# Fused two-layer graph kernel in raw Bass: GAT attention, then degree-normalised diffusion plus cosine attention, with the adjacency kept on chip as uint8

A Trainium2 kernel in raw Bass, reviewed for correctness before it was run.

## The reference

~~~python
import numpy as np
import jax
import jax.numpy as jnp
def _softmax(x, axis=-1):
    return jax.nn.softmax(x, axis=axis)
def _gelu(x):
    return jax.nn.gelu(x, approximate=True)
def _silu(x):
    return jax.nn.silu(x)
def _sigmoid(x):
    return jax.nn.sigmoid(x)
def _layernorm(x, axis=-1, eps=1e-05):
    m = jnp.mean(x, axis=axis, keepdims=True)
    v = jnp.var(x, axis=axis, keepdims=True)
    return (x - m) / jnp.sqrt(v + eps)
def _scatter_add(tgt, idx, src, axis=0):
    return tgt.at[idx].add(src)
def _segment_sum(src, seg, n):
    return jax.ops.segment_sum(src, seg, n)
kernel_name = 'mk_adj_preln_d2_adj_r2_3a23d5'
def setup_inputs(seed: int=0):
    np.random.seed(seed)
    _w = jnp.asarray
    def _rec_inputs():
        import jax
        import jax.numpy as jnp
        _gk = jax.random.key(seed)
        x = -0.000929 + 1 * jax.random.normal(jax.random.fold_in(_gk, 1), (4096, 128), jnp.float32)
        _a = jax.random.bernoulli(jax.random.fold_in(_gk, 2), 0.00390625, (4096, 4096))
        _a = jnp.logical_or(_a, jnp.eye(4096, dtype=bool))
        _af = _a.astype(jnp.float32)
        adj = _af
        return (x, adj)
    x, adj = _rec_inputs()
    def _L0_gnn_setup():
        import jax, jax.numpy as jnp
        import numpy as np
        N, DIN, DOUT = (4096, 128, 128)
        NEG = -9000000000000000.0
        ALPHA = 0.2
        key = jax.random.key(seed)
        kx, ka, kw, ks, kr = jax.random.split(key, 5)
        X = jax.random.normal(kx, (N, DIN), dtype=jnp.float32)
        A = (jax.random.uniform(ka, (N, N)) < 0.01).astype(jnp.float32)
        A = A.at[jnp.arange(N), jnp.arange(N)].set(1.0)
        lim_w = float(np.sqrt(6.0 / (DIN + DOUT)))
        W = jax.random.uniform(kw, (DOUT, DIN), jnp.float32, -lim_w, lim_w)
        b = jnp.zeros((DOUT,), jnp.float32)
        lim_a = float(np.sqrt(6.0 / (DOUT + 1)))
        a_s = jax.random.uniform(ks, (DOUT, 1), jnp.float32, -lim_a, lim_a)
        a_r = jax.random.uniform(kr, (DOUT, 1), jnp.float32, -lim_a, lim_a)
        return {'X': X, 'A': A, 'W': W, 'b': b, 'a_s': a_s, 'a_r': a_r}
    _L0_gnn_all = _L0_gnn_setup()
    _L0_gnn_in = {k: v for k, v in _L0_gnn_all.items() if k in ('W', 'b', 'a_s', 'a_r')}
    del _L0_gnn_all
    def _L1_gnn_setup():
        import jax, jax.numpy as jnp
        import numpy as np
        N, D = (4096, 128)
        EDGE_PROB = 0.005
        COS_EPS = 1e-08
        key = jax.random.key(seed)
        kx, ka = jax.random.split(key)
        x = jax.random.normal(kx, (N, D), dtype=jnp.float32)
        adj = (jax.random.uniform(ka, (N, N)) < EDGE_PROB).astype(jnp.float32)
        return {'t': jnp.float32(0.0), 'x': x, 'adj': adj, 'alpha': jnp.float32(0.5), 'beta': jnp.float32(1.0)}
    _L1_gnn_all = _L1_gnn_setup()
    _L1_gnn_in = {k: v for k, v in _L1_gnn_all.items() if k in ('t', 'alpha', 'beta')}
    del _L1_gnn_all
    return {'x': x, 'adj': adj, 'L0_gnn_W': _L0_gnn_in['W'], 'L0_gnn_b': _L0_gnn_in['b'], 'L0_gnn_a_s': _L0_gnn_in['a_s'], 'L0_gnn_a_r': _L0_gnn_in['a_r'], 'L1_gnn_t': _L1_gnn_in['t'], 'L1_gnn_alpha': _L1_gnn_in['alpha'], 'L1_gnn_beta': _L1_gnn_in['beta']}
def reference(x, adj, L0_gnn_W, L0_gnn_b, L0_gnn_a_s, L0_gnn_a_r, L1_gnn_t, L1_gnn_alpha, L1_gnn_beta):
    import jax
    import jax.numpy as jnp
    def _L0_gnn_ref(X, A, W, b, a_s, a_r):
        import jax, jax.numpy as jnp
        import numpy as np
        N, DIN, DOUT = (4096, 128, 128)
        NEG = -9000000000000000.0
        ALPHA = 0.2
        H = X @ W.T + b
        s = H @ a_s
        r = H @ a_r
        e = jax.nn.leaky_relu(A * s + A * r.T, negative_slope=ALPHA)
        masked = jnp.where(A > 0, e, NEG)
        att = jax.nn.softmax(masked, axis=1)
        H_out = att @ H
        return H_out
    def _L1_gnn_ref(t, x, adj, alpha, beta):
        import jax, jax.numpy as jnp
        import numpy as np
        N, D = (4096, 128)
        EDGE_PROB = 0.005
        COS_EPS = 1e-08
        deg = jnp.clip(adj.sum(axis=1), 1.0)
        dis = deg ** (-0.5)
        adj_norm = dis[:, None] * adj * dis[None, :]
        diffusion = adj_norm @ x - x
        norms = jnp.maximum(jnp.linalg.norm(x, axis=-1), COS_EPS)
        sim = x @ x.T / (norms[:, None] * norms[None, :])
        attn = jax.nn.softmax(beta * sim * adj, axis=1)
        attn = jax.lax.stop_gradient(attn)
        return diffusion + jax.nn.sigmoid(alpha) * (attn @ x - x)
    h = jnp.maximum(_layernorm(x, axis=-1), 0.0)
    x = x + _L0_gnn_ref(h, adj, L0_gnn_W, L0_gnn_b, L0_gnn_a_s, L0_gnn_a_r)
    h = jnp.maximum(_layernorm(x, axis=-1), 0.0)
    x = x + _L1_gnn_ref(L1_gnn_t, h, adj, L1_gnn_alpha, L1_gnn_beta)
    return x
_drawn_inputs = setup_inputs
def setup_inputs(seed=0):
    import zlib
    import numpy as np
    out = dict(_drawn_inputs(seed))
    spreads = {'L0_gnn_b': (0.0, 0.1)}
    factors = {}
    for name, (base, spread) in spreads.items():
        noise = np.random.default_rng([zlib.crc32(name.encode()), seed]).standard_normal(out[name].shape)
        drawn = base * np.exp(spread * noise) if base else spread * noise
        out[name] = jnp.asarray(drawn.astype(out[name].dtype))
    for name, factor in factors.items():
        out[name] = (out[name] * factor).astype(out[name].dtype)
    return out
~~~

## The kernel

A first version; none has passed the check yet.

The kernel runs both pre-norm layers over 4096 nodes in one launch. It streams the transposed adjacency once and keeps it in SBUF as uint8. The GAT softmax is factored into `max(vj, c_i)` times per-node factors, and node degrees are summed on TensorE from bf16 pairs of adjacency tiles during the same pass. The second layer uses hi/lo fp16 splits for the diffusion and similarity matmuls, and a softmax that treats non-edges as the constant `exp(-|beta|)`. Five hand-written engine streams are ordered by semaphores, and the large buffers are reused between phases.

~~~python
from contextlib import ExitStack
import concourse.bass as bass
from concourse import mybir
ALU = mybir.AluOpType
ACT = mybir.ActivationFunctionType
F32 = mybir.dt.float32
F16 = mybir.dt.float16
BF16 = mybir.dt.bfloat16
U8 = mybir.dt.uint8
AX = mybir.AxisListType
P = 128
SLOPE = 0.2
LN_EPS = 1e-5
COS_EPS = 1e-8
HN_SCALE = 256.0
DH_SCALE = 1024.0
def gat_then_cosine_diffusion(nc, x, adjT, W, WT, a_s_cols, a_r, a_s, b_rows, b_cols, alpha, beta, out):
    N, D = x.shape
    T = N // P
    CW = 1024
    C = N // CW
    R = CW // P
    A = D + 1
    BK = 3
    NT = C * T
    SLOTS = 4
    ASLOTS = 4
    assert D == P and N == C * CW
    def bank(r):
        return r // BK, (r % BK) * A
    BANKS = [(k, min(BK, R - BK * k)) for k in range((R + BK - 1) // BK)]
    with ExitStack() as ctx:
        def sb(name, shape, dt=F32):
            return ctx.enter_context(nc.sbuf_tensor(name, shape, dt))
        def sem(name):
            return ctx.enter_context(nc.semaphore(name))
        adj8 = sb("adj8", [P, NT, CW], U8)
        stage = sb("stage", [P, SLOTS, CW])
        cbuf = sb("cbuf", [P, T * A])
        gbuf = sb("gbuf", [P, T, A])
        res = sb("res", [P, T, D])
        wt = sb("wt", [P, 2, CW])
        ident = sb("ident", [P, P])
        ones = sb("ones", [P, P])
        pair = sb("pair", [P, CW], BF16)
        ones16 = sb("ones16", [P, 2], BF16)
        zeros = sb("zeros", [P, P], F16)
        tot = sb("tot", [P, A])
        bst = sb("bst", [P, R, 6])
        mv = sb("mv", [P, T, 2])
        rin = sb("rin", [P, T])
        rout = sb("rout", [P, T])
        half = sb("half", [P, T])
        dis = sb("dis", [P, T])
        disd = sb("disd", [P, T])
        vj = sb("vj", [P, T])
        gj = sb("gj", [P, T])
        rden = sb("rden", [P, R])
        sc = sb("sc", [P, 24])
        (C_RMAX, C_RTOP, C_M8R, C_M2R, C_MBS, C_BAS, C_EMA, C_SIG, C_MSIG, C_BETA, C_ALPHA,
         C_BSC, C_NB, C_E0, C_AS, C_T) = range(16)
        def col(k):
            return sc[:, k:k + 1]
        cb = cbuf[:, 0:N]
        h1a = cbuf[:, :].rearrange("p (t a) -> p t a", a=A)
        h1 = h1a[:, :, 0:D]
        late = adj8[:, NT - T:NT, :].rearrange("p n i -> p (n i)").bitcast(F32)
        h0 = late[:, 0:T * D].rearrange("p (t d) -> p t d", d=D)
        h0T = late[:, T * D:2 * T * D]
        LATE = NT - T - 4
        wk = adj8[:, LATE:NT - T, :].rearrange("p n i -> p (n i)").bitcast(F32)
        w_sb, as_sb, bc_sb = wk[:, 0:128], wk[:, 128:256], wk[:, 256:384]
        ar_as = wk[:, 384:386]
        brow = wk[:, 386:386 + A]
        wtr = wk[:, 520:520 + A]
        ws_sb = wk[:, 652:652 + P]
        hn = stage[:, :, :].rearrange("p s i -> p (s i)").rearrange("p (t d) -> p t d", d=D)
        dh = stage[:, :, :].rearrange("p s i -> p (s i)").bitcast(F16).rearrange("p (t k d) -> p t k d", k=2, d=D)
        a16 = wt[:, :, :].rearrange("p s i -> p (s i)").bitcast(BF16).rearrange("p (s i) -> p s i", s=ASLOTS)
        hnT = gbuf[:, :, :].rearrange("p t a -> p (t a)")[:, 0:N].bitcast(F16).rearrange("p (k i) -> p k i", k=2)
        fin = stage[:, 2:4, :].rearrange("p s i -> p (s i)")[:, 0:R * A].rearrange("p (r a) -> p r a", a=A)
        ps = ctx.enter_context(nc.psum_tensor("ps", [P, 8, 512], F32))
        zb = ps[:, 0:4, :]
        acc = ps[:, 4:7, :]
        misc = ps[:, 7, :]
        def area(k):
            return zb[:, 2 * k:2 * k + 2, :].rearrange("p b i -> p (b i)")
        def accs(k, n):
            return acc[:, k, 0:n * A].rearrange("p (r a) -> p r a", a=A)
        x_loaded = [sem(f"x_loaded{q}") for q in range(C)]
        w_loaded = sem("w_loaded")
        stage_loaded = [sem(f"stage_loaded{s}") for s in range(SLOTS)]
        adj_kept = sem("adj_kept")
        consts_ready = sem("consts_ready")
        rsqrt_asked = sem("rsqrt_asked")
        rsqrt_done = sem("rsqrt_done")
        dve_step = sem("dve_step")
        act_step = sem("act_step")
        wprod_ready = sem("wprod_ready")
        wprod_kept = sem("wprod_kept")
        h0_ready = sem("h0_ready")
        h0T_psum = sem("h0T_psum")
        h0T_ready = sem("h0T_ready")
        H_psum = sem("H_psum")
        H_kept = sem("H_kept")
        s_psum = sem("s_psum")
        s_kept = sem("s_kept")
        rmax_part = sem("rmax_part")
        rmax_row = sem("rmax_row")
        rmax_one = sem("rmax_one")
        rmax_all = sem("rmax_all")
        shift_ready = sem("shift_ready")
        vg_ready = sem("vg_ready")
        c_raw = sem("c_raw")
        scal_ready = sem("scal_ready")
        g_ready = sem("g_ready")
        p_ready = sem("p_ready")
        p_used = sem("p_used")
        rden_ready = sem("rden_ready")
        acc_free = sem("acc_free")
        hn_ready = sem("hn_ready")
        hnT_psum = sem("hnT_psum")
        hnT_hi = sem("hnT_hi")
        hnT_lo = sem("hnT_lo")
        tot_psum = sem("tot_psum")
        dtmp_ready = sem("dtmp_ready")
        dh_hi = sem("dh_hi")
        dh_lo = sem("dh_lo")
        pair_ready = sem("pair_ready")
        pair_used = sem("pair_used")
        a16_ready = sem("a16_ready")
        a16_used = sem("a16_used")
        d_free = sem("d_free")
        d_low = sem("d_low")
        z_ready = sem("z_ready")
        q_ready = sem("q_ready")
        y_ready = sem("y_ready")
        y_used = sem("y_used")
        fin_ready = sem("fin_ready")
        out_ready = sem("out_ready")
        stored = sem("stored")
        xt = x.rearrange("(t p) d -> p t d", p=P)
        ot = out.rearrange("(t p) d -> p t d", p=P)
        at = adjT.rearrange("(t p) (c i) -> c t p i", p=P, i=CW)
        block = ctx.enter_context(nc.Block())
        @block.sync
        def _(sp):
            def load(c, g, waits):
                for s in range(SLOTS):
                    if waits:
                        sp.wait_ge(adj_kept, c * T + g * SLOTS + s - (SLOTS - 1))
                    sp.dma_start(stage[:, s, :], at[c, g * SLOTS + s]).then_inc(stage_loaded[s], 16)
            load(0, 0, False)
            with sp.Fori(1, T // SLOTS) as g:
                load(0, g, True)
            with sp.Fori(1, C) as c:
                with sp.Fori(0, T // SLOTS) as g:
                    load(c, g, True)
            for c in range(C):
                sp.wait_ge(out_ready, c + 1)
                sp.dma_start(ot[:, c * R:(c + 1) * R, :], res[:, c * R:(c + 1) * R, :]).then_inc(stored, 16)
            sp.wait_ge(stored, 16 * C)
        @block.gpsimd
        def _(pool):
            pool.memset(ident[:, :], 0.0).then_inc(consts_ready, 1)
            pool.memset(ones[:, :], 1.0).then_inc(consts_ready, 1)
            pool.memset(half[:, :], -0.5).then_inc(consts_ready, 1)
            pool.memset(ones16[:, :], 1.0).then_inc(consts_ready, 1)
            pool.memset(zeros[:, :], 0.0).then_inc(consts_ready, 1)
            pool.wait_ge(consts_ready, 5)
            pool.affine_select(out=ident[:, :], in_=ident[:, :], compare_op=ALU.not_equal, fill=1.0, base=0,
                               pattern=[[-1, P]], channel_multiplier=1).then_inc(consts_ready, 1)
            done = 0
            for norm in ("ln0", "ln1"):
                for q in range(C):
                    pool.wait_ge(rsqrt_asked, done + 1)
                    w = slice(q * R, (q + 1) * R)
                    nc.gpsimd.tensor_tensor(rout[:, w], rin[:, w], half[:, w], ALU.pow).then_inc(rsqrt_done, 1)
                    done += 1
            pool.wait_ge(rsqrt_asked, done + 1)
            nc.gpsimd.tensor_tensor(dis[:, :], rin[:, :], half[:, :], ALU.pow).then_inc(rsqrt_done, 1)
            pool.wait_ge(rsqrt_asked, done + 2)
            nc.gpsimd.tensor_tensor(rout[:, :], rin[:, :], half[:, :], ALU.pow).then_inc(rsqrt_done, 1)
        @block.scalar
        def _(act):
            for q in range(C):
                act.dma_start(res[:, q * R:(q + 1) * R, :], xt[:, q * R:(q + 1) * R, :]).then_inc(x_loaded[q], 16)
                if q == 0:
                    act.dma_start(w_sb, W).then_inc(w_loaded, 16)
                    act.dma_start(wtr[:, 0:D], WT).then_inc(w_loaded, 16)
                    act.dma_start(as_sb, a_s_cols).then_inc(w_loaded, 16)
                    act.dma_start(bc_sb, b_cols).then_inc(w_loaded, 16)
                    act.dma_start(brow[:, 0:D], b_rows).then_inc(w_loaded, 16)
                    act.dma_start(ar_as[:, 0:1], a_r).then_inc(w_loaded, 16)
                    act.dma_start(ar_as[:, 1:2], a_s).then_inc(w_loaded, 16)
                    act.dma_start(col(C_ALPHA), alpha).then_inc(w_loaded, 16)
                    act.dma_start(col(C_BETA), beta).then_inc(w_loaded, 16)
            act.wait_ge(wprod_ready, 1)
            nc.scalar.activation(ws_sb, misc[:, 0:P], ACT.Copy).then_inc(wprod_kept, 1)
            nc.scalar.activation(wtr[:, D:A], misc[:, 128:129], ACT.Copy).then_inc(wprod_kept, 1)
            nc.scalar.activation(brow[:, D:A], misc[:, 130:131], ACT.Copy).then_inc(wprod_kept, 1)
            nc.scalar.activation(col(C_BAS), misc[:, 131:132], ACT.Copy).then_inc(wprod_kept, 1)
            for q in range(C):
                w = slice(q * CW, (q + 1) * CW)
                act.wait_ge(h0T_psum, q + 1)
                nc.scalar.activation(h0T[:, w], area(q % 2), ACT.Copy).then_inc(h0T_ready, 1)
                act.wait_ge(s_psum, q + 1)
                nc.scalar.activation(cb[:, w], area(q % 2), ACT.Copy).then_inc(s_kept, 1)
            act.wait_ge(w_loaded, 16 * 9)
            nc.scalar.activation(col(C_EMA), col(C_ALPHA), ACT.Exp, scale=-1.0).then_inc(scal_ready, 1)
            act.wait_ge(shift_ready, 1)
            nc.scalar.activation(vj[:, :], gbuf[:, :, D], ACT.Exp, bias=col(C_M8R), scale=1 - SLOPE).then_inc(vg_ready, 1)
            nc.scalar.activation(gj[:, :], gbuf[:, :, D], ACT.Exp, bias=col(C_M2R), scale=SLOPE).then_inc(vg_ready, 1)
            act.wait_ge(s_kept, C)
            for q in range(C):
                w = slice(q * CW, (q + 1) * CW)
                nc.scalar.activation(cb[:, w], cb[:, w], ACT.Exp, bias=col(C_MBS), scale=-(1 - SLOPE)).then_inc(c_raw, 1)
            nc.scalar.activation(col(C_E0), col(C_NB), ACT.Exp).then_inc(scal_ready, 1)
            def keep(g):
                for s in range(SLOTS):
                    act.wait_ge(stage_loaded[s], 16 * g + 16)
                    nc.scalar.activation(adj8[:, g * SLOTS + s, :], stage[:, s, :],
                                         ACT.Copy).then_inc(adj_kept, 1)
            with act.Fori(0, LATE // SLOTS) as g:
                keep(g)
            act.wait_ge(g_ready, 1)
            with act.Fori(LATE // SLOTS, NT // SLOTS) as g:
                keep(g)
            for q in range(C):
                act.wait_ge(hnT_psum, q + 1)
                nc.scalar.activation(hnT[:, 0, q * CW:(q + 1) * CW], area(q % 2), ACT.Copy).then_inc(hnT_hi, 1)
            for q in range(C):
                act.wait_ge(dtmp_ready, q + 1)
                nc.scalar.activation(dh[:, q * R:(q + 1) * R, 0, :],
                                     wt[:, q % 2, :].rearrange("p (t d) -> p t d", d=D),
                                     ACT.Copy).then_inc(dh_hi, 1)
            act.wait_ge(a16_used, NT)
            def weight(n, par, waits):
                act.wait_ge(z_ready, n + 1)
                if waits:
                    act.wait_ge(y_ready, n - 1)
                nc.scalar.activation(stage[:, par, :], area(par), ACT.Exp, bias=col(C_NB),
                                     scale=col(C_BSC)).then_inc(q_ready, 1)
            weight(0, 0, False)
            weight(1, 1, False)
            with act.Fori(1, NT // 2) as k:
                weight(2 * k, 0, True)
                weight(2 * k + 1, 1, True)
        @block.tensor
        def _(pe):
            pe.wait_ge(w_loaded, 16 * 9)
            pe.matmul(misc[:, 0:P], w_sb, as_sb, start=True, stop=True)
            pe.matmul(misc[:, 128:129], w_sb, ar_as[:, 0:1], start=True, stop=True)
            pe.matmul(misc[:, 130:132], bc_sb, ar_as, start=True, stop=True).then_inc(wprod_ready, 1)
            pe.wait_ge(consts_ready, 6)
            for q in range(C):
                pe.wait_ge(h0_ready, q + 1)
                if q >= 2:
                    pe.wait_ge(s_kept, q - 1)
                for t in range(R):
                    mm = pe.transpose(area(q % 2)[:, t * P:(t + 1) * P], h0[:, q * R + t, :], ident[:, :])
                mm.then_inc(h0T_psum, 1)
                pe.wait_ge(h0T_ready, q + 1)
                if q == 0:
                    pe.wait_ge(wprod_kept, 4)
                if q >= 1:
                    pe.wait_ge(H_kept, q)
                for t in range(R):
                    k, o = bank(t)
                    mm = pe.matmul(acc[:, k, o:o + A], h0T[:, (q * R + t) * P:(q * R + t + 1) * P], wtr,
                                   start=True, stop=True)
                mm.then_inc(H_psum, 1)
                for f in range(CW // 512):
                    mm = pe.matmul(zb[:, 2 * (q % 2) + f, :], ws_sb,
                                   h0T[:, q * CW + f * 512:q * CW + (f + 1) * 512], start=True, stop=True)
                mm.then_inc(s_psum, 1)
            pe.wait_ge(rmax_part, 1)
            pe.transpose(misc[0:1, 256:256 + P], col(C_RMAX), ident[:, :]).then_inc(rmax_row, 1)
            pe.wait_ge(rmax_one, 1)
            pe.matmul(misc[:, 400:401], ones[0:1, :], sc[0:1, C_RTOP:C_RTOP + 1],
                      start=True, stop=True).then_inc(rmax_all, 1)
            pe.wait_ge(g_ready, 1)
            pe.matmul(misc[:, 0:T], zeros[:, :], zeros[:, 0:T], start=True, stop=False, skip_group_check=True)
            def attend(c, k, first):
                for par in range(2):
                    n = c * T + 2 * k + par
                    pe.wait_ge(p_ready, n + 1)
                    for r in range(R):
                        b, o = bank(r)
                        mm = pe.matmul(acc[:, b, o:o + A], wt[:, par, r * P:(r + 1) * P], gbuf[:, 2 * k + par, :],
                                       start=first and par == 0 and r % BK == 0, stop=False, skip_group_check=True)
                    mm.then_inc(p_used, 1)
                pe.wait_ge(pair_ready, c * (T // 2) + k + 1)
                for r in range(R):
                    mm = pe.matmul(misc[:, bass.ds(c * R + r, 1)], pair[:, r * P:(r + 1) * P], ones16[:, 0:1],
                                   start=False, stop=False, skip_group_check=True)
                mm.then_inc(pair_used, 1)
            with pe.Fori(0, C) as c:
                pe.wait_ge(acc_free, c)
                attend(c, 0, True)
                with pe.Fori(1, T // 2) as k:
                    attend(c, k, False)
            for q in range(C):
                pe.wait_ge(hn_ready, q + 1)
                if q >= 2:
                    pe.wait_ge(hnT_lo, q - 1)
                for t in range(R):
                    mm = pe.transpose(area(q % 2)[:, t * P:(t + 1) * P], hn[:, q * R + t, :], ident[:, :])
                mm.then_inc(hnT_psum, 1)
            for t in range(T):
                mm = pe.matmul(acc[:, 2, 0:A], ones[:, :], h1a[:, t, :], start=(t == 0), stop=(t == T - 1))
            mm.then_inc(tot_psum, 1)
            pe.wait_ge(dh_lo, C)
            def diffuse(c, t, slot, area_no, first):
                n = c * T + t
                pe.wait_ge(a16_ready, n + 1)
                for r in range(R):
                    mm = pe.matmul(ps[:, 4 * area_no + r // 2, (r % 2) * 2 * D:(r % 2 + 1) * 2 * D],
                                   a16[:, slot, r * P:(r + 1) * P], dh[:, t, :, :].rearrange("p k d -> p (k d)"),
                                   start=first and r % 2 == 0, stop=False, skip_group_check=True)
                mm.then_inc(a16_used, 1)
            with pe.Fori(0, C // 2) as c2:
                for half_no in range(2):
                    c = 2 * c2 + half_no
                    pe.wait_ge(d_free, 2 * c2)
                    for t in range(ASLOTS):
                        diffuse(c, t, t, half_no, t == 0)
                    with pe.Fori(1, T // ASLOTS) as g:
                        for s in range(ASLOTS):
                            diffuse(c, g * ASLOTS + s, s, half_no, False)
            def cosine(c, t, n, par, waits):
                if waits:
                    pe.wait_ge(q_ready, n - 1)
                for a, b in ((0, 0), (0, 1), (1, 0)):
                    for f in range(CW // 512):
                        mm = pe.matmul(zb[:, 2 * par + f, :], hnT[:, a, bass.ds(t * P, P)],
                                       hnT[:, b, bass.ds(c * CW + f * 512, 512)],
                                       start=(a, b) == (0, 0), stop=a == 1, skip_group_check=True)
                mm.then_inc(z_ready, 1)
            def weigh(t, n, par, first):
                pe.wait_ge(y_ready, n + 1)
                for r in range(R):
                    b, o = bank(r)
                    mm = pe.matmul(acc[:, b, o:o + A], wt[:, par, r * P:(r + 1) * P], h1a[:, t, :],
                                   start=first and r % BK == 0, stop=False, skip_group_check=True)
                mm.then_inc(y_used, 1)
            def chunk(c, last):
                n0 = c * T
                cosine(c, 1, n0 + 1, 1, True)
                pe.wait_ge(acc_free, C + c)
                weigh(0, n0, 0, True)
                cosine(c, 2, n0 + 2, 0, True)
                weigh(1, n0 + 1, 1, False)
                with pe.Fori(1, T // 2 - 1) as k:
                    cosine(c, 2 * k + 1, n0 + 2 * k + 1, 1, True)
                    weigh(2 * k, n0 + 2 * k, 0, False)
                    cosine(c, 2 * k + 2, n0 + 2 * k + 2, 0, True)
                    weigh(2 * k + 1, n0 + 2 * k + 1, 1, False)
                cosine(c, T - 1, n0 + T - 1, 1, True)
                weigh(T - 2, n0 + T - 2, 0, False)
                if not last:
                    cosine(c + 1, 0, n0 + T, 0, True)
                weigh(T - 1, n0 + T - 1, 1, False)
            pe.wait_ge(d_free, C)
            cosine(0, 0, 0, 0, False)
            with pe.Fori(0, C - 1) as c:
                chunk(c, False)
            chunk(C - 1, True)
        @block.vector
        def _(dve):
            steps = [0]
            asked = [0]
            def link(ins):
                steps[0] += 1
                ins.then_inc(dve_step, 1)
                dve.wait_ge(dve_step, steps[0])
            def rsqrt():
                dve.wait_ge(rsqrt_done, asked[0])
            def ask(ins):
                asked[0] += 1
                ins.then_inc(rsqrt_asked, 1)
            def layer_norm_relu(q, dst):
                w = slice(q * R, (q + 1) * R)
                for t in range(R):
                    ins = nc.vector.bn_stats(bst[:, t, :], res[:, q * R + t, :])
                link(ins)
                for t in range(R):
                    ins = nc.vector.bn_aggr(mv[:, q * R + t, :], bst[:, t, :])
                link(ins)
                ask(nc.vector.tensor_scalar(rin[:, w], mv[:, w, 1], LN_EPS, None, ALU.add))
                link(nc.vector.tensor_tensor(dst[:, w, :], res[:, w, :],
                                             mv[:, w, 0:1].broadcast_to([P, R, D]), ALU.subtract))
                rsqrt()
                return nc.vector.scalar_tensor_tensor(
                    out=dst[:, w, :], in0=dst[:, w, :], scalar=0.0,
                    in1=rout[:, w].unsqueeze(2).broadcast_to([P, R, D]), op0=ALU.max, op1=ALU.mult)
            def keep_H(q):
                dve.wait_ge(H_psum, q + 1)
                if q == 0:
                    dve.wait_ge(wprod_kept, 4)
                for k, n in BANKS:
                    t0 = q * R + k * BK
                    ins = nc.vector.tensor_tensor(gbuf[:, t0:t0 + n, :], accs(k, n),
                                                  brow.unsqueeze(1).broadcast_to([P, n, A]), ALU.add)
                ins.then_inc(H_kept, 1)
            for q in range(C):
                dve.wait_ge(x_loaded[q], 16)
                layer_norm_relu(q, h0).then_inc(h0_ready, 1)
                if q >= 1:
                    keep_H(q - 1)
            keep_H(C - 1)
            dve.wait_ge(H_kept, C)
            nc.vector.tensor_reduce(col(C_RMAX), gbuf[:, :, D], AX.X, ALU.max).then_inc(rmax_part, 1)
            dve.wait_ge(scal_ready, 1)
            link(nc.vector.tensor_scalar(col(C_T), col(C_EMA), 1.0, None, ALU.add))
            link(nc.vector.reciprocal(col(C_SIG), col(C_T)))
            nc.vector.tensor_scalar(col(C_MSIG), col(C_SIG), -1.0, -1.0, ALU.mult, ALU.add)
            nc.vector.tensor_scalar(col(C_BSC), col(C_BETA), 1.0 / HN_SCALE ** 2, None, ALU.mult)
            nc.vector.scalar_tensor_tensor(out=col(C_NB), in0=col(C_BETA), scalar=-1.0, in1=col(C_BETA),
                                           op0=ALU.mult, op1=ALU.min)
            dve.wait_ge(rmax_row, 1)
            nc.vector.tensor_reduce(sc[0:1, C_RTOP:C_RTOP + 1], misc[0:1, 256:256 + P], AX.X,
                                    ALU.max).then_inc(rmax_one, 1)
            dve.wait_ge(rmax_all, 1)
            nc.vector.tensor_scalar(col(C_M8R), misc[:, 400:401], -(1 - SLOPE), None, ALU.mult)
            nc.vector.tensor_scalar(col(C_M2R), misc[:, 400:401], -SLOPE, None, ALU.mult)
            link(nc.vector.tensor_scalar(col(C_AS), col(C_BAS), -(1 - SLOPE), None, ALU.mult))
            nc.vector.tensor_tensor(col(C_MBS), col(C_AS), col(C_M8R), ALU.add).then_inc(shift_ready, 1)
            dve.wait_ge(vg_ready, 2)
            link(nc.vector.tensor_tensor(gbuf[:, :, 0:D], gbuf[:, :, 0:D],
                                         gj[:, :].unsqueeze(2).broadcast_to([P, T, D]), ALU.mult))
            nc.vector.tensor_copy(gbuf[:, :, D], gj[:, :])
            for q in range(C):
                dve.wait_ge(c_raw, q + 1)
                ins = nc.vector.tensor_scalar(cb[:, q * CW:(q + 1) * CW], cb[:, q * CW:(q + 1) * CW], 1.0, None, ALU.min)
            ins.then_inc(g_ready, 1)
            dve.wait_ge(g_ready, 1)
            def edge_weights(c, t, par, waits):
                n = c * T + t
                dve.wait_ge(adj_kept, n + 1)
                if waits:
                    dve.wait_ge(p_used, n - 1)
                nc.vector.scalar_tensor_tensor(out=wt[:, par, :], in0=cb[:, bass.ds(c * CW, CW)],
                                               scalar=vj[:, bass.ds(t, 1)], in1=adj8[:, n, :],
                                               op0=ALU.max, op1=ALU.mult).then_inc(p_ready, 1)
            def degree_pair(m, waits):
                if waits:
                    dve.wait_ge(pair_used, m)
                nc.vector.tensor_tensor(pair[:, :], adj8[:, 2 * m, :], adj8[:, 2 * m + 1, :],
                                        ALU.add).then_inc(pair_ready, 1)
            def add_attention(c):
                dve.wait_ge(p_used, c * T + T)
                for k, n in BANKS:
                    ins = nc.vector.reciprocal(rden[:, k * BK:k * BK + n], accs(k, n)[:, :, D])
                ins.then_inc(rden_ready, 1)
                dve.wait_ge(rden_ready, c + 1)
                for r in range(R):
                    b, o = bank(r)
                    row = res[:, bass.ds(c * R + r, 1), :].squeeze(1)
                    ins = nc.vector.scalar_tensor_tensor(out=row, in0=acc[:, b, o:o + D], scalar=rden[:, r:r + 1],
                                                         in1=row, op0=ALU.mult, op1=ALU.add)
                ins.then_inc(acc_free, 1)
            def edge_rest(c):
                with dve.Fori(1, T // 2) as k:
                    edge_weights(c, 2 * k, 0, True)
                    edge_weights(c, 2 * k + 1, 1, True)
                    degree_pair(c * (T // 2) + k, True)
            edge_weights(0, 0, 0, False)
            edge_weights(0, 1, 1, False)
            degree_pair(0, False)
            with dve.Fori(0, C - 1) as c:
                edge_rest(c)
                edge_weights(c + 1, 0, 0, True)
                edge_weights(c + 1, 1, 1, True)
                degree_pair((c + 1) * (T // 2), True)
                add_attention(c)
            edge_rest(C - 1)
            add_attention(C - 1)
            dve.wait_ge(acc_free, C)
            for q in range(C):
                link(layer_norm_relu(q, h1))
            nc.vector.memset(h1a[:, :, D:A], 1.0)
            ask(nc.vector.tensor_scalar(rin[:, :], misc[:, 0:T], 1.0, None, ALU.max))
            link(nc.vector.tensor_tensor(hn[:, :, :], h1, h1, ALU.mult))
            link(nc.vector.tensor_reduce(mv[:, :, 0], hn[:, :, :], AX.X, ALU.add))
            rsqrt()
            ask(nc.vector.tensor_scalar(rin[:, :], mv[:, :, 0], COS_EPS ** 2, None, ALU.max))
            nc.vector.tensor_scalar(disd[:, :], dis[:, :], 1.0 / DH_SCALE, None, ALU.mult)
            rsqrt()
            link(nc.vector.tensor_scalar(rout[:, :], rout[:, :], HN_SCALE, None, ALU.mult))
            for q in range(C):
                w = slice(q * R, (q + 1) * R)
                nc.vector.tensor_tensor(hn[:, w, :], h1[:, w, :], rout[:, w].unsqueeze(2).broadcast_to([P, R, D]),
                                        ALU.mult).then_inc(hn_ready, 1)
            for q in range(C):
                dve.wait_ge(hnT_hi, q + 1)
                w = slice(q * CW, (q + 1) * CW)
                nc.vector.tensor_tensor(hnT[:, 1, w], area(q % 2), hnT[:, 0, w], ALU.subtract).then_inc(hnT_lo, 1)
            dve.wait_ge(hnT_psum, C)
            for q in range(C):
                w = slice(q * R, (q + 1) * R)
                tmp = wt[:, q % 2, :].rearrange("p (t d) -> p t d", d=D)
                link(nc.vector.tensor_tensor(tmp, h1[:, w, :], dis[:, w].unsqueeze(2).broadcast_to([P, R, D]), ALU.mult))
                nc.vector.tensor_scalar(tmp, tmp, DH_SCALE, None, ALU.mult).then_inc(dtmp_ready, 1)
                dve.wait_ge(dtmp_ready, q + 1)
                dve.wait_ge(dh_hi, q + 1)
                nc.vector.tensor_tensor(dh[:, w, 1, :], tmp, dh[:, w, 0, :], ALU.subtract).then_inc(dh_lo, 1)
            dve.wait_ge(scal_ready, 2)
            dve.wait_ge(tot_psum, 1)
            link(nc.vector.tensor_scalar(tot[:, :], acc[:, 2, 0:A], col(C_E0), None, ALU.mult))
            link(nc.vector.scalar_tensor_tensor(out=res[:, :, :], in0=h1, scalar=col(C_MSIG), in1=res[:, :, :],
                                                op0=ALU.mult, op1=ALU.add))
            def widen(n, slot, waits):
                if waits:
                    dve.wait_ge(a16_used, n - (ASLOTS - 1))
                nc.vector.tensor_copy(a16[:, slot, :], adj8[:, n, :]).then_inc(a16_ready, 1)
            def add_diffusion(c, half_no):
                dve.wait_ge(a16_used, c * T + T)
                for k in (1, 0):
                    for r in range(R):
                        row = res[:, bass.ds(c * R + r, 1), :].squeeze(1)
                        o = (r % 2) * 2 * D + k * D
                        ins = nc.vector.scalar_tensor_tensor(
                            out=row, in0=ps[:, 4 * half_no + r // 2, o:o + D], scalar=disd[:, bass.ds(c * R + r, 1)],
                            in1=row, op0=ALU.mult, op1=ALU.add)
                    ins.then_inc(d_low if k else d_free, 1)
                    if k:
                        dve.wait_ge(d_low, c + 1)
            def widen_rest(c):
                with dve.Fori(1, T // ASLOTS) as g:
                    for s in range(ASLOTS):
                        widen(c * T + g * ASLOTS + s, s, True)
            for s in range(ASLOTS):
                widen(s, s, False)
            with dve.Fori(0, C // 2 - 1) as c2:
                for half_no in range(2):
                    widen_rest(2 * c2 + half_no)
                    for s in range(ASLOTS):
                        widen((2 * c2 + half_no + 1) * T + s, s, True)
                    add_diffusion(2 * c2 + half_no, half_no)
            widen_rest(C - 2)
            for s in range(ASLOTS):
                widen((C - 1) * T + s, s, True)
            add_diffusion(C - 2, 0)
            widen_rest(C - 1)
            add_diffusion(C - 1, 1)
            dve.wait_ge(d_free, C)
            def mask(n, par, waits):
                dve.wait_ge(q_ready, n + 1)
                if waits:
                    dve.wait_ge(y_used, n - 1)
                nc.vector.scalar_tensor_tensor(out=wt[:, par, :], in0=stage[:, par, :], scalar=col(C_E0),
                                               in1=adj8[:, n, :], op0=ALU.subtract, op1=ALU.mult).then_inc(y_ready, 1)
            def finish(c):
                dve.wait_ge(y_used, c * T + T)
                for k, n in BANKS:
                    ins = nc.vector.tensor_tensor(fin[:, k * BK:k * BK + n, :], accs(k, n),
                                                  tot[:, :].unsqueeze(1).broadcast_to([P, n, A]), ALU.add)
                ins.then_inc(acc_free, 1)
                dve.wait_ge(acc_free, C + 1 + c)
                nc.vector.reciprocal(rden[:, :], fin[:, :, D]).then_inc(fin_ready, 1)
                dve.wait_ge(fin_ready, 2 * c + 1)
                nc.vector.tensor_scalar(rden[:, :], rden[:, :], col(C_SIG), None, ALU.mult).then_inc(fin_ready, 1)
                dve.wait_ge(fin_ready, 2 * c + 2)
                for r in range(R):
                    row = res[:, bass.ds(c * R + r, 1), :].squeeze(1)
                    ins = nc.vector.scalar_tensor_tensor(out=row, in0=fin[:, r, 0:D], scalar=rden[:, r:r + 1],
                                                         in1=row, op0=ALU.mult, op1=ALU.add)
                ins.then_inc(out_ready, 1)
            def mask_rest(c):
                with dve.Fori(1, T // 2) as k:
                    mask(c * T + 2 * k, 0, True)
                    mask(c * T + 2 * k + 1, 1, True)
            mask(0, 0, False)
            mask(1, 1, False)
            with dve.Fori(0, C - 1) as c:
                mask_rest(c)
                mask(c * T + T, 0, True)
                mask(c * T + T + 1, 1, True)
                finish(c)
            mask_rest(C - 1)
            finish(C - 1)
def kernel(**inputs):
    import numpy as _np
    import concourse.bacc as _bacc
    from concourse import mybir as _mybir
    from concourse.bass_utils import run_bass_kernel_spmd as _run
    x = _np.ascontiguousarray(inputs["x"])
    n = x.shape[1]
    b = _np.asarray(inputs["L0_gnn_b"])
    W = _np.asarray(inputs["L0_gnn_W"])
    a_s = _np.asarray(inputs["L0_gnn_a_s"])
    arrays = {
        "x": x,
        "adjT": _np.asarray(inputs["adj"]).T,
        "W": W,
        "WT": W.T,
        "a_s_cols": _np.broadcast_to(a_s, (n, n)),
        "a_r": _np.asarray(inputs["L0_gnn_a_r"]),
        "a_s": a_s,
        "b_rows": _np.broadcast_to(b[None, :], (n, n)),
        "b_cols": _np.broadcast_to(b[:, None], (n, n)),
        "alpha": _np.broadcast_to(_np.asarray(inputs["L1_gnn_alpha"]), (n, 1)),
        "beta": _np.broadcast_to(_np.asarray(inputs["L1_gnn_beta"]), (n, 1)),
    }
    arrays = {k: _np.ascontiguousarray(v) for k, v in arrays.items()}
    nc = _bacc.Bacc("TRN2", target_bir_lowering=False, num_devices=1)
    args = [nc.dram_tensor(k, v.shape, _mybir.dt.from_np(v.dtype), kind="ExternalInput").ap()
            for k, v in arrays.items()]
    args.append(nc.dram_tensor("out", x.shape, _mybir.dt.from_np(x.dtype), kind="ExternalOutput").ap())
    gat_then_cosine_diffusion(nc, *args)
    r = _run(nc, [arrays], core_ids=[0])
    return r.results[0]["out"]
~~~

## The check

The check is the build for the chip, then a run in the instruction-level simulator with its race detector on. The run must end, and the outputs must be finite and agree with the reference within bounds. The ways it can end:

A. it passes
B. a data race: two accesses to the same memory (SBUF, PSUM or DRAM) that nothing orders, a PSUM bank conflict among them
C. a semaphore race: a wait that different increments can meet, or an increment or clear that is not ordered with a wait and can change what the wait sees
D. deadlock or hang: instructions wait on each other for ever, whether the build finds the cycle, the simulator stops, or the run times out
E. NaN or inf turns up in an output or on the way
F. wrong values: finite, but they differ from the reference by more than the check allows
G. a read of memory that was never written or still holds another tile's data, or an access out of bounds
H. the build refuses the kernel: no space, an operand or instruction that the hardware rules do not allow, or a check of the builder such as low-precision accumulation
I. the chip stops the program with an error

## The review, before the run

Sizes: T=32, C=4, R=8, A=129, NT=128.

**Space.** `adj8` takes 128 KiB per partition. With `stage`, `cbuf`, `gbuf`, `res`, `wt` and the small tensors the sum is about 210,400 bytes, under the roughly 208 KiB (212,992) that are usable. PSUM is exactly eight banks. Three groups of 129 columns fit a bank.

**Adjacency stream.** Slot reuse waits for `adj_kept >= n-3`, which is right for four slots. Each `stage_loaded[s]` has one DMA in flight. Slots 92..127 hold weights, `h0` and `h0T`, and ACT refills them only after `g_ready`. Safe.

**First layer setup.** `area(q%2)` is guarded by `h0T_ready` and `s_kept`, `acc` by `H_kept`, and `brow` through `wprod_kept`. `w_loaded` is awaited at its full 16*9 for nine DMAs. The Pool requests count 4+4+1+1=10 on both sides.

**Attention loop.** `wt` reuse waits for `p_used >= n-1`. `acc_free` goes 1..4, and PE waits for c before chunk c. `start` on r=0,3,6 clears the bank once, so the other columns overwrite on first touch. Safe.

**Degrees: the least trusted place.** `attend` finishes both attention tiles first. Its last attention matmul carries `mm.then_inc(p_used, 1)`. Only then does PE wait for `pair_ready`, issue eight matmuls into `misc[:, bass.ds(c * R + r, 1)]`, and increment `pair_used`.

For c=3, k=15 the p_used count reaches 128 before the pair m=63 is accumulated into columns 24..31. Only that pair's completion takes `pair_used` to 64.

On DVE, the last `degree_pair(63, True)` waits for `pair_used >= 63`, which protects the `pair` buffer but not the sum. Then `add_attention(C - 1)` waits for `p_used` 128.

Everything DVE waits on after that is `rden_ready`, `acc_free`, `dve_step` or `rsqrt_done`. The first three are its own increments. The last comes from Pool, which has waited only on DVE and on its own `consts_ready`.

DVE then executes `ask(nc.vector.tensor_scalar(rin[:, :], misc[:, 0:T], 1.0, None, ALU.max))`. No wait for `pair_used >= 64` exists anywhere. The read of `misc[:, 0:32]` is therefore unordered with PE's last eight writes to the same columns and bank.

Four layer norms lie between the two, so values would probably be right in time. Elapsed time is not an ordering, though, and a race detector should report it. The Trainium skill's PSUM page also asks for a semaphore guard per bank and quadrant between a TensorE write and a VectorE read. A wait on `pair_used` for `NT // 2` before that line would close it.

**Second layer.**
- `hn` and `dh` reuse `stage` after `adj_kept` 128 and `hnT_psum` 4.
- `hnT` reuses `gbuf` after the transposes that follow attention on PE.
- `a16` reuses `wt` after `dh_hi`.
- Diffusion area 1 covers `tot` in bank 6 and the degrees in bank 7. DVE reads both before any `a16_ready`.
- `d_free` at 2*c2 protects both areas and does not deadlock.
- `add_diffusion` separates its two updates of `res` by `d_low`.
- Cosine tiles wait for `q_ready >= n-1`, exponentials for `y_ready >= n-1`, masks for `y_used >= n-1`.
- PE issues `cosine(c+1, 1)` before waiting for `acc_free`, so DVE's two early masks can finish. No cycle.
- Output stores wait for `out_ready`, and the rows are disjoint.

**Numerics.** Capping `c_i` at 1 cancels in the softmax because `vj` never exceeds 1. `tot` times `C_E0` plus `(q - E0) * adj` equals the full softmax sums. The scales 256 and 1024 stay inside fp16. Degrees accumulate exactly.

**Build doubts.** The gpsimd `ALU.pow`, the bf16-by-fp16 matmul in `diffuse`, and runtime integer indices such as `adj8[:, n, :]` depend on the builder. Nothing in the code contradicts them.

Chances: A 6%, B 80%, C 1%, D 2%, E 1%, F 2%, G 1%, H 6%, I 1%.

Forecast: B

## The result

The version failed with a data race.

~~~text
PsumBankConflict: PSUM bank conflict (core 0): DVE READ(ps) and the earlier PE WRITE(ps) both use PSUM bank 7, partitions 0-31, and nothing orders them: the earlier instruction is PE instruction #1614 and engine DVE is only synchronized with PE instructions through #1606. Two engines may not access one 2048-byte PSUM bank within the same 32-partition quadrant at the same time, reads included and whether or not their bytes overlap (here partitions 0-127 on PE and 0-127 on DVE): the bank is one single-ported RAM per partition and the hardware does not arbitrate. On trn2 the NEFF runs to completion and NRT reports TRAINIUM_NC_ERROR_TYPE_PSUM_COLLISION (NRT_EXEC_COMPLETED_WITH_ERR, code 1004), a colliding read can return corrupted data and a colliding Activation or DVE write is mostly dropped; measured for every pairing of a PE write, an Activation read or write and a DVE read or write in one block, clean across quadrants and across banks. Order the two with a semaphore wait, or put them on different banks. (neuron-cc's scheduler fences such pairs, in a pass concourse does not run; Tile serializes the accesses to each PSUM bank.)
Prior Instruction I-632 :  PE Matmult out=[dt.float32@ps_set:R[PE_tmp_572][[4096, 128], [1, 1]]] in=[dt.bfloat16@ones16_set:[[2, 128], [1, 1]], dt.bfloat16@pair_set+896:[[1024, 128], [1, 128]]] start_tensor_calc=False stop_tensor_calc=False tile_size=(128, 128) tile_position=(0, 0)  update:S[pair_used]++1
Current Instruction I-1894 : DVE TensorScalarPtr out=[dt.float32@rin_set:[[32, 128], [1, 32]]] in=[dt.float32@ps_set+3584:[[4096, 128], [1, 32]], 1] op0=AluOpType.max reverse0=False op1=AluOpType.bypass reverse1=False apply_transpose=False is_tensor_scalar_addr=False is_scalar_tensor_tensor=False is_tensor_tensor_scan=False negate_second_output=False  update:S[rsqrt_asked]++1
~~~

## The repair

A later version passed the same check. Against the failing version:

~~~diff
--- before.py
+++ after.py
@@ -480,6 +480,7 @@
             for q in range(C):
                 link(layer_norm_relu(q, h1))
             nc.vector.memset(h1a[:, :, D:A], 1.0)
+            dve.wait_ge(pair_used, NT // 2)
             ask(nc.vector.tensor_scalar(rin[:, :], misc[:, 0:T], 1.0, None, ALU.max))
             link(nc.vector.tensor_tensor(hn[:, :, :], h1, h1, ALU.mult))
             link(nc.vector.tensor_reduce(mv[:, :, 0], hn[:, :, :], AX.X, ALU.add))
~~~

## Why

**The fault.** The degree sums sit in bank 7 (`misc = ps[:, 7, :]`). PE adds to them once per pair of adjacency tiles. In `attend`, each trip first runs the attention matmuls of two tiles, and each tile ends in `mm.then_inc(p_used, 1)`. PE then waits for `pair_ready` and issues eight degree matmuls, the last of which carries `mm.then_inc(pair_used, 1)`. In every trip, `p_used` therefore reaches its final value before that trip's degree matmuls.

DVE reads the sums with `ask(nc.vector.tensor_scalar(rin[:, :], misc[:, 0:T], 1.0, None, ALU.max))`. Its last wait on a PE increment before that line is `dve.wait_ge(p_used, c * T + T)` in `add_attention(C - 1)`, that is `p_used >= 128`. The later waits are on `rden_ready`, `acc_free` and `dve_step`, which DVE raises itself, and on `rsqrt_done`. Pool raises `rsqrt_done` after waiting only for DVE's requests and its own `consts_ready`. The highest earlier wait on `pair_used` is in the last `degree_pair`, with m=63. It covers pairs 0..62 and precedes the matmuls of pair 63.

**The numbers in the message.** PE instructions can be counted if only matmuls and transposes are numbered.

- The weight products are 3.
- Each of the four setup quarters has 8 transposes, 8 matmuls and 2 matmuls, 72 in all.
- The maximum takes 2 and the zero matmul 1, which brings the count to 78.
- The attention phase has 4 chunks of 16 trips, each of 16 attention and 8 degree matmuls, which is 1536.

The total is 1614. PE #1614 is thus the last degree matmul of c=3, k=15, r=7. This agrees with the printed `pair_set+896` (7 × 128) and `update:S[pair_used]++1`. Eight earlier, #1606 is the last attention matmul of tile 127, which takes `p_used` to 128. That is exactly where the message says DVE's knowledge of PE ends. The DVE operand `ps_set+3584` is 7 × 512, the start of bank 7.

**The repair.** The only changed line is `dve.wait_ge(pair_used, NT // 2)`, placed directly before the read. `pair_used` rises once per trip, 4 × 16 = 64 times, and `NT // 2` is 64, so only the last increment can satisfy the wait. That increment is on the last degree matmul itself, and PE matmuls complete in program order. When the wait passes, all degree writes have landed.

This is a cure: it removes both the bank conflict and the possible read of an incomplete sum. No cycle arises, because DVE has already issued `pair_ready` for pair 63 before it reaches the wait. PE needs nothing further from DVE to finish those eight matmuls.

**What is not settled.** The message reports missing ordering. It does not show that the two accesses overlapped in time or that a degree came out short. Four layer norms stand between `add_attention(C - 1)` and the read, so the sums may have been complete every time. The values from the failing version are not shown.

## On a chip

It could do harm: the Trainium skill's PSUM page says that a TensorE write and a VectorE read of one bank and quadrant at the same time raise a collision error (status 1004), and that the colliding read mostly returns wrong data. By the code, a read that came early could also miss some or all of pair 63's contribution to the degrees in columns 24..31. Nothing shown says how often the two would meet in time, with four layer norms between them.

## The review in hindsight

The review named the cause and the right letter. The deciding step was to separate the two PE counters by program order: "For c=3, k=15 the p_used count reaches 128 before the pair m=63 is accumulated into columns 24..31." It then listed every later DVE wait and found that none carried news of PE.

It also kept apart what `degree_pair(63, True)` protects, the `pair` buffer, from what it leaves open, the sum. It declined to count elapsed time as an ordering.

The tool's #1606 is the last PE instruction before that gap and #1614 the last one in it, and the wait the review proposed is the one the repair adds. Its build doubts about `ALU.pow` on gpsimd and the mixed-dtype matmul were answered by the later version, which passed with those lines unchanged. No real flaw shows.

## What to carry to other kernels

When one engine raises two semaphores in a loop, find which comes last in the final trip. A wait on the earlier one says nothing about the instructions between the two. A semaphore that hands a source buffer back is often also the only completion signal for the PSUM sum made from it, and where it is, the reader of the sum must wait for the count that includes the sum's last write. Check this at each change of phase by listing every wait between the last producer and the first reader. Work placed between them is not an ordering.
